# A change to a kernel

A Trainium2 kernel in raw Bass. Each change is traced through the code before it is run; then its result is given, and at the end why.

## The inputs

From the reference program:

~~~python
kernel_name = 'mk_conv_seq_d2_conv_nchw512_8b27bb'
~~~

The reference program's inputs, by name, type and shape:

~~~text
x: float32 [1, 512, 64, 64]
L0_conv_gn_w: float32 [512]
L0_conv_gn_b: float32 [512]
L0_conv_wq: float32 [512, 512]
L0_conv_bq: float32 [512]
L0_conv_wk: float32 [512, 512]
L0_conv_bk: float32 [512]
L0_conv_wv: float32 [512, 512]
L0_conv_bv: float32 [512]
L0_conv_wo: float32 [512, 512]
L0_conv_bo: float32 [512]
L1_conv_w_qkv: float32 [1536, 512]
L1_conv_w_dw: float32 [1536, 1, 5, 5]
L1_conv_w_pw: float32 [192, 8, 8]
L1_conv_w_proj: float32 [512, 1024]
L1_conv_bn_gamma: float32 [512]
L1_conv_bn_beta: float32 [512]
~~~

## The kernel

This version passes the check below. Parts that the changes do not touch are left out, as marked.

~~~python
from contextlib import ExitStack
import concourse.bass as bass
from concourse import mybir
F32 = mybir.dt.float32
F32R = mybir.dt.float32r
ALU = mybir.AluOpType
ACT = mybir.ActivationFunctionType
AX = mybir.AxisListType
P = 128
C = 512
IMG = 64
N = IMG * IMG
KC = C // P
BANK = 512
CHUNKS = N // BANK
GN_GROUP = 16
GN_EPS = 1e-6
HEADS = 16
HD = C // HEADS
SCALE = float(HD) ** -0.5
CREDIT = 8
def done(n):
    return n + CREDIT
class Scratch:
    def __init__(self, nc):
        self.qh = nc.dram_tensor("scratch_qh", (C, N), F32, kind="Internal").ap()
        self.ql = nc.dram_tensor("scratch_ql", (C, N), F32, kind="Internal").ap()
        self.kh = nc.dram_tensor("scratch_kh", (C, N), F32, kind="Internal").ap()
        self.kl = nc.dram_tensor("scratch_kl", (C, N), F32, kind="Internal").ap()
        self.num = nc.dram_tensor("scratch_num", (2, GROUPS, P, N), F32, kind="Internal").ap()
# ... lines 31 to 37 stand in the diff
            return ctx.enter_context(nc.sbuf_tensor(name, shape, dt))
        def sem(name):
            return ctx.enter_context(nc.semaphore(name))
        xs = sb("a_x", [P, KC, N])
        w = {r: sb(f"a_w{r}", [P, KC, C]) for r in "qkv"}
        par = sb("a_par", [P, KC, 4])
# ... lines 44 to 58 left out
        ps = [ctx.enter_context(nc.psum_tensor(f"a_ps{i}", [P, BANK], F32)) for i in range(8)]
# ... lines 60 to 79 left out
        def _(sp):
# ... lines 81 to 87 left out
            with sp.Fori(0, CHUNKS // 2) as i:
                for b in range(2):
                    n = i * 2 + b
                    for r, (hi_d, lo_d) in enumerate(((scr.qh, scr.ql), (scr.kh, scr.kl))):
# ... lines 92 to 99 left out
        def _(dve):
# ... lines 101 to 117 left out
            def affine(norm):
# ... lines 119 to 123 left out
                dve.tensor_tensor(spread[:], dev[:], mv[:, :, 1], ALU.add).then_inc(spread_ready, 1)
                dve.wait_ge(gsum, 2 * norm + 2)
                dve.tensor_scalar(var[:], ps[1][:, 0:KC], GN_EPS, None, ALU.add).then_inc(var_ready, 1)
# ... lines 127 to 130 left out
                link(dve.tensor_scalar(tmp[:], tmp[:], -0.5, 1.5, ALU.mult, ALU.add))
# ... lines 132 to 137 left out
            link(dve.tensor_tensor(mv[:, :, 0], tmp[:], aff[:, 0, 1, :], ALU.add))
# ... lines 139 to 142 left out
            for at in (slice(0, BANK), slice(BANK, N)):
                for k in range(KC):
                    dve.tensor_scalar(xs[:, k, at], xs[:, k, at], aff[:, 0, 0, k:k + 1],
                                      aff[:, 0, 1, k:k + 1], ALU.mult, ALU.add).then_inc(qn_ready, 1)
            with dve.Fori(0, CHUNKS // 2) as i:
                for b in range(2):
                    n = i * 2 + b
                    for m in range(8):
# ... lines 151 to 156 left out
                        dve.scalar_tensor_tensor(low[:, r, t, :], ps[g % 8][:], bias,
                                                 high[:, r, t, :].bitcast(F32), ALU.add,
                                                 ALU.subtract).then_inc(low_done, 1)
                    for t in range(4):
                        g = b * TILES + 8 + t
                        dve.wait_ge(mm_done, done(n * TILES + 8 + t + 1))
                        dve.tensor_tensor(v_tok[:, n * 4 + t, :], ps[g % 8][:], bv_rows[:],
                                          ALU.add).then_inc(v_done, 1)
        @block.scalar
        def _(act):
# ... lines 167 to 173 left out
            def normalise(n, b):
                for k in range(KC):
                    last = act.activation(vn[:, b, k, :], xs[:, k, bass.ds(n * BANK, BANK)], ACT.Identity,
                                          bias=aff[:, 1, 1, k:k + 1], scale=aff[:, 1, 0, k:k + 1])
                last.then_inc(vn_ready, 1)
            def pair(i, final):
# ... lines 180 to 195 left out
            with act.Fori(0, CHUNKS // 2 - 1) as i:
                pair(i, False)
            pair(CHUNKS // 2 - 1, True)
        @block.tensor
        def _(pe):
# ... lines 201 to 210 left out
            with pe.Fori(0, CHUNKS // 2) as i:
                for b in range(2):
                    n = i * 2 + b
                    for m in range(TILES):
# ... lines 215 to 223 left out
                        elif m >= 8:
                            pe.wait_ge(low_done, done(n * 8 + m - 8 + 1))
                        r, t = m // 4, m % 4
                        for k in range(KC):
                            if r == 0:
                                lhs, rhs = w["q"][:, k, t * P:(t + 1) * P], xs[:, k, bass.ds(n * BANK, BANK)]
                            elif r == 1:
# ... lines 231 to 235 left out
def stage_attention(nc, x, scr, v_tok, x1, x_in, ident_d):
    UNIT = 1024
    UNITS = N // UNIT
    KT = N // P
    PAIRS = KT // 2
    HS = 2 * KT
    OCT = 8
    OCTS = KT // OCT
    ADDS = 5
    SUMS = 3 * HD
# ... lines 246 to 252 stand in the diff
    TURNS = HEADS // HEADS_PER_TURN
    ALL = HEADS * UNITS
    PBUF = 2 * OCT
# ... lines 256 to 261 stand in the diff
            return ctx.enter_context(nc.sbuf_tensor(name, shape, dt))
        def pb(name, shape):
            return ctx.enter_context(nc.psum_tensor(name, shape, F32))
        def sem(name):
            return ctx.enter_context(nc.semaphore(name))
        kst = sb("b_kst", [P, 2, N], F32R)
        qst = sb("b_qst", [P, QBUF, UNIT], F32R)
        vst = sb("b_vst", [P, 2, KT, HD])
        prob = sb("b_prob", [P, PBUF, UNIT])
        sums = sb("b_sums", [P, 2, 2, UNIT])
        ones = sb("b_ones", [P, 1])
        mx = sb("b_mx", [P, 2, QT, CHUNKS])
        mtop = sb("b_mtop", [P, QT])
# ... lines 275 to 286 stand in the diff
        v_in = sem("b_v_in")
        shift_in = sem("b_shift_in")
        scored = sem("b_scored")
        exped = sem("b_exped")
        times_v_done = sem("b_times_v_done")
        dve_added = sem("b_dve_added")
        pool_added = sem("b_pool_added")
        den_done = sem("b_den_done")
        max_mm = sem("b_max_mm")
        max_read = sem("b_max_read")
        top_ready = sem("b_top_ready")
        turned = sem("b_turned")
        shift_high = sem("b_shift_high")
        shift_low = sem("b_shift_low")
        out_read = sem("b_out_read")
        den_read = sem("b_den_read")
        out_stored = sem("b_out_stored")
        den_stored = sem("b_den_stored")
        counted = (*k_in, *q_in, v_in, shift_in, scored, exped, times_v_done, dve_added, pool_added,
                   den_done, max_mm, max_read, top_ready, turned, shift_high, shift_low, out_read, den_read, out_stored,
                   den_stored)
        heads = {n: a.rearrange("(h d) n -> h d n", d=HD) for n, a in
                 (("qh", scr.qh), ("ql", scr.ql), ("kh", scr.kh), ("kl", scr.kl))}
# ... lines 310 to 331 stand in the diff
            return isinstance(u, int) and u == n
        def back(bank, n, period):
            return next(d for d in range(1, period) if bank((n - d) % period) == bank(n))
        def units(i):
            for par in range(HEADS_PER_TURN):
                for c in range(UNITS):
                    head = i * HEADS_PER_TURN + par
                    yield head * UNITS + c, head, par, c
        @block.sync
        def _(sp):
            for s in counted:
                sp.sem_inc(s, MAX_CREDIT if s in (max_mm, max_read) else CREDIT)
            sp.dma_start(ident[:], ident_d).then_inc(consts, 16)
            def load_k(head, par):
                for row, name in ((0, "kh"), (HD, "kl"), (2 * HD, "kh")):
                    sp.dma_start(kst[row:row + HD, par, :].bitcast(F32), heads[name][head]).then_inc(k_in[par], 16)
            def load_q(head, c, b):
                for row, name in ((0, "qh"), (HD, "qh"), (2 * HD, "ql")):
                    sp.dma_start(qst[row:row + HD, b, :].bitcast(F32),
                                 heads[name][head, :, c * UNIT:(c + 1) * UNIT]).then_inc(q_in[b], 16)
            def load_shift(u, b):
                sp.wait_ge(shift_low, done(u + 1))
                for half, row in ((0, mhigh), (1, mlow)):
                    sp.dma_start(qst[SUMS + half:SUMS + half + 1, b, :].bitcast(F32).rearrange(
                        "o (t j) -> o t j", j=P),
                        row[:].bitcast(F32)).then_inc(shift_in, 16)
            def store(u, head, c):
                sp.wait_ge(out_read, done(u + 1))
                for half in (1, 0):
# ... lines 361 to 371 stand in the diff
                sp.dma_start(x1[:, :, at], x.rearrange("(k p) n -> p k n", p=P)[:, :, at]).then_inc(x_in, 16)
            load_k(0, 0)
            load_q(0, 0, 0)
            load_q(0, 1, 1)
            load_k(1, 1)
            load_q(0, 2, 2)
            load_shift(0, 0)
            def turn(i, first, final):
# ... lines 380 to 386 stand in the diff
                    if c == 0 and not (first and par == 0) and not (final and par == 1):
# ... lines 388 to 402 stand in the diff
                p = prob[:, b * OCT:(b + 1) * OCT, :]
                a_, b_ = sums[:, b, 0, :], sums[:, b, 1, :]
                pool.wait_ge(den_done, done(g - 1))
                pool.wait_ge(exped, done((g * OCT + 2) * 2))
                pool.tensor_tensor(a_, p[:, 0, :], p[:, 1, :], ALU.add).then_inc(pool_added, 1)
                for n, (acc, step) in enumerate(((a_, 2), (a_, 3), (b_, 6), (b_, 7))):
                    pool.wait_ge(pool_added, done(g * ADDS + n + 1))
                    pool.wait_ge(exped, done((g * OCT + step + 1) * 2))
                    if n == 2:
                        pool.wait_ge(dve_added, done(g + 1))
                    pool.tensor_tensor(acc, acc, p[:, step, :], ALU.add).then_inc(pool_added, 1)
            with pool.Fori(0, ALL * OCTS // 2) as j:
                for b in range(2):
                    eight_steps(j * 2 + b, b)
        def max_part(pair):
            n = (pair + EARLY) % PAIRS * PER_PAIR
# ... lines 419 to 436 stand in the diff
                pe.matmul(pscore[score_bank(hs)][:], kst[0:FULL, par, kt * P:(kt + 1) * P],
                          qst[0:FULL, b, at], start=True, stop=True).then_inc(scored, 1)
            def times_v(u, head, par, c, pair):
                if pair == 0:
                    pe.wait_ge(out_read, done(u))
                    if c == 0:
                        pe.wait_ge(v_in, done(head + 1))
                pe.wait_ge(exped, done(u * HS + (2 * pair + 2) * 2))
                for half in range(2):
                    for odd in range(2):
                        kt = 2 * pair + odd
                        row = (half * 2 + odd) * HD
                        mm = pe.matmul(pout[row:row + HD, :], vst[:, par, kt, :],
# ... lines 450 to 475 stand in the diff
                    behind = not (first and place == 0)
                    pe.wait_ge(shift_in, done((u + 1) * 32))
                    for pair in range(PAIRS):
                        ahead, products = max_part(pair)
                        target = place + ahead
                        if final and target >= TURN:
                            products = ()
                        t_par, t_buf = target // UNITS % 2, target % QBUF
                        if pair == PAIRS - EARLY and products:
# ... lines 485 to 494 stand in the diff
                                    times_v(u, head, par, c, old)
                                elif behind:
# ... lines 497 to 532 stand in the diff
            def unit(u, head, par, c, behind, values, shift):
                for kt in range(KT):
                    if kt % 2 == 0:
                        act.wait_ge(times_v_done, done(u * PAIRS + kt // 2 - PBUF // 2 + 1))
                    if kt % OCT == 0:
                        act.wait_ge(pool_added, done((u * OCTS + kt // OCT - 1) * ADDS))
                    for half in range(2):
                        hs = 2 * kt + half
                        act.wait_ge(scored, done(u * HS + hs + 1))
                        act.activation(prob[:, kt % PBUF, half * BANK:(half + 1) * BANK],
                                       pscore[score_bank(hs)][:], ACT.Exp,
# ... lines 544 to 600 stand in the diff
                    for pair in range(PAIRS):
                        ahead, products = max_part(pair)
                        if final and place + ahead >= TURN:
                            products = ()
                        shift = not (final and place == TURN - 1)
                        if pair == PAIRS - EARLY and shift:
                            top(u + 1, (place + 1) % 2)
                        for n in range(PER_PAIR):
                            if n == PER_PAIR - 1 and pair % (OCT // 2) == OCT // 2 - 1:
# ... lines 610 to 618 stand in the diff
def stage_output(nc, x1, x_in, chan_o, woT, ident_d, scr):
    R2 = 0.5 ** 0.5
    RING = 3
    WIDE = N // 2
    with ExitStack() as ctx:
        def sb(name, shape, dt=F32):
            return ctx.enter_context(nc.sbuf_tensor(name, shape, dt))
        def pb(name):
            return ctx.enter_context(nc.psum_tensor(name, [P, BANK], F32))
# ... lines 628 to 630 left out
        w_hi = sb("c_w_hi", [P, KC, C], F32R)
        w_lo = sb("c_w_lo", [P, KC, C], F32R)
        bo = sb("c_bo", [P, KC])
        bor = sb("c_bor", [P, KC])
        ident = sb("c_ident", [P, P])
        att = sb("c_att", [P, RING, KC, BANK])
# ... lines 637 to 643 stand in the diff
        sel = sb("c_sel", [P, CHUNKS, HEADS, HD], F32R)
        pinv = [pb(f"c_pinv{k}") for k in range(KC)]
        pout = [pb(f"c_pout{t}") for t in range(KC)]
        den_in = sem("c_den_in")
        ident_in = sem("c_ident_in")
        w_in = sem("c_w_in")
        att_in = [sem(f"c_att_in{r}") for r in range(RING)]
        chain = sem("c_chain")
# ... lines 652 to 659 left out
        att_low = sem("c_att_low")
        bor_ready = sem("c_bor_ready")
        scaled = sem("c_scaled")
        mm_done = sem("c_mm_done")
        added = sem("c_added")
# ... lines 665 to 672 stand in the diff
                if n >= RING:
                    sp.wait_ge(att_low, n - RING + 1)
                for s, dst in ((0, att), (1, odd)):
                    sp.dma_start(dst[:, r, :, :], scr.att[s].rearrange("(k h) d n -> (h d) k n", k=KC)[
                        :, :, at]).then_inc(att_in[r], 16)
# ... lines 678 to 681 left out
        def _(pe):
# ... lines 683 to 693 left out
            for n in range(CHUNKS):
                if n + 1 < CHUNKS:
                    lay_out(n + 1)
                for t in range(KC):
# ... lines 698 to 707 left out
                    for k in range(KC):
                        mm = pe.matmul(pout[t][:], w_hi[:, k, t * P:(t + 1) * P], att_lo[:, n % 2, k, :],
                                       start=False, stop=(k == KC - 1))
                    mm.then_inc(mm_done, 1)
        @block.scalar
        def _(act):
            act.wait_ge(ident_in, 16)
            rows = ident[:].rearrange("p (h n) -> p n h", n=CHUNKS)
            for n in range(CHUNKS):
                act.activation(sel[:, n, :, :], rows[:, n, :].unsqueeze(2).to_broadcast([P, HEADS, HD]),
                               ACT.Copy).then_inc(selected, 1)
            act.wait_ge(w_in, 32)
            act.activation(w_hi[:], w[:], ACT.Copy).then_inc(w_high, 1)
# ... lines 721 to 723 left out
            def scale(half):
                for k in range(KC):
                    at = x1[:, k, half * WIDE:(half + 1) * WIDE]
                    act.activation(at, at, ACT.Identity, bias=bor[:, k:k + 1], scale=R2).then_inc(scaled, 1)
            scale(0)
            for n in range(CHUNKS):
# ... lines 730 to 732 left out
                act.activation(att_hi[:, n % 2, :, :], att[:, n % RING, :, :], ACT.Copy).then_inc(att_high, 1)
                if n == 1:
                    scale(1)
        @block.vector
        def _(dve):
            def quotients(n):
                r = n % RING
                dve.wait_ge(att_in[r], (n // RING + 1) * 32)
                dve.tensor_tensor(att[:, r, :, :], att[:, r, :, :], odd[:, r, :, :], ALU.add).then_inc(joined, 1)
                dve.wait_ge(joined, n + 1)
                for k in range(KC):
                    dve.wait_ge(spread, n * KC + k + 1)
                    dve.tensor_tensor(att[:, r, k, :], att[:, r, k, :], pinv[k][:], ALU.mult).then_inc(divided, 1)
            def low(n):
                dve.wait_ge(att_high, n + 1)
                if n >= 2:
# ... lines 749 to 761 stand in the diff
            dve.tensor_tensor(w_lo[:], w[:], w_hi[:].bitcast(F32), ALU.subtract).then_inc(w_split, 1)
            low(0)
            for n in range(CHUNKS):
                if n + 1 < CHUNKS:
                    quotients(n + 1)
                if n * BANK % WIDE == 0:
                    dve.wait_ge(scaled, (n * BANK // WIDE + 1) * KC)
                for t in range(KC):
# ... lines 770 to 773 left out
                    dve.scalar_tensor_tensor(at, pout[t][:], R2, at, ALU.mult, ALU.add).then_inc(added, 1)
GH = 8
ROLES = 3
GROUPS = C // P
# ... lines 778 to 780 left out
HPG = P // GH
EPS_ATT = 1e-15
def stage_linear(nc, w_all, dw_all, pw_all, mask_d, heads_d, ident_d, scr, x1):
# ... lines 784 to 787 left out
    SUB = BANK // P
    K, V, Q = range(ROLES)
    LAG = {K: 1, V: 1, Q: 3}
    RING = 4
    OUT_RING = 4
    BLK = P // 4
# ... lines 794 to 806 left out
    number, before, latest = {}, {}, {}
    for s in range(STEPS):
        for kind in "xc":
            for i in posts_at[s][kind]:
                parts = (("num", 0), ("den", 1)) if role_of(i) == Q else (("tr", 1 if kind == "x" else 0),)
                for what, bank in parts:
                    n = len(number)
                    number[kind, i, what] = n
                    before[n] = latest.get(bank)
                    latest[bank] = n
    final = {(kind, i): number[kind, i, "den" if role_of(i) == Q else "tr"] for kind, i in PIECES}
    v_order = [p for s in range(STEPS) for p in times_at[s]]
    v_number = {p: n for n, p in enumerate(v_order)}
    q_order = sorted((p for p in PIECES if role_of(p[1]) == Q), key=lambda p: number[(*p, "den")])
    q_number = {p: n for n, p in enumerate(q_order)}
# ... lines 822 to 825 left out
    with ExitStack() as ctx:
        def sb(name, shape, dt=F32):
            return ctx.enter_context(nc.sbuf_tensor(name, shape, dt))
        def pb(name):
            return ctx.enter_context(nc.psum_tensor(name, [P, BANK], F32))
# ... lines 831 to 840 left out
        piece = {kind: sb(f"d_piece_{kind}", [P, RING, BANK]) for kind in "cx"}
# ... lines 842 to 847 left out
        den = sb("d_den", [HPG, OUT_RING, BANK])
# ... lines 849 to 851 left out
        ident = sb("d_ident", [P, P])
        pmain, pvk = pb("d_pmain"), pb("d_pvk")
        pdw = [pb(f"d_pdw{i}") for i in range(4)]
        ppost = [pb(f"d_ppost{i}") for i in range(2)]
        consts = sem("d_consts")
# ... lines 857 to 874 left out
        def _(sp):
            for dst, src in ((mask, mask_d), (hmask, heads_d), (ident, ident_d)):
                sp.dma_start(dst[:], src).then_inc(consts, 16)
            for r in range(4):
                at = slice(r * BLK, (r + 1) * BLK)
                sp.dma_start(maskq[at, :], mask_d[at, at]).then_inc(consts, 16)
# ... lines 881 to 889 left out
            def store(kind, i):
                q, n, at = q_number[kind, i], chunk_of(kind, i), part_of(kind)
                r = q % OUT_RING
                sp.wait_ge(post_read, number[kind, i, "den"] + 1)
                sp.dma_start(scr.num[at, group_of(i), :, n * BANK:(n + 1) * BANK],
                             num[:, r, :]).then_inc(stored[r], 16)
                sp.dma_start(scr.den[at, group_of(i), :, n * BANK:(n + 1) * BANK],
                             den[:, r, :]).then_inc(stored[r], 16)
# ... lines 898 to 910 left out
        def _(pool):
            pool.wait_ge(consts, 16 * 7)
# ... lines 913 to 924 left out
            def blocks(g, kind):
                at = part_of(kind)
                pool.wait_ge(vk_read, g * 2 + at + 1)
                if g:
                    i = ((g - 1) * ROLES + Q) * CHUNKS + CHUNKS - 1
                    pool.wait_ge(post_done, number[kind, i, "den"] + 1)
# ... lines 931 to 943 left out
        def _(pe):
            pe.wait_ge(consts, 16 * 7)
            pe.wait_ge(zeroed, 6)
            def conv1(i):
# ... lines 948 to 953 left out
                for k in range(KC):
                    mm = pe.matmul(pmain[:], w[:, b, k, :], x1[:, k, n * BANK:(n + 1) * BANK],
                                   start=(k == 0), stop=(k == KC - 1))
                mm.then_inc(c_done, 1)
            def conv5(T):
# ... lines 959 to 963 left out
                for tap in range(TAPN):
                    dy, dx = tap // TAPS, tap % TAPS
                    for r in range(4):
                        rows = slice(r * BLK, (r + 1) * BLK)
                        for c in range(SUPER):
                            y = (ALONE + c) * ROWS + dy
                            mm = pe.matmul(pdw[r][c * BLK:(c + 1) * BLK, :].rearrange("p (r c) -> p r c", c=IMG),
                                           wtap[rows, b, tap, :], ypad[rows, b, y:y + ROWS, dx:dx + IMG],
                                           start=(tap == 0), stop=(tap == TAPN - 1))
                mm.then_inc(burst_done, 1)
# ... lines 974 to 999 left out
            def times_k(kind, i):
# ... lines 1001 to 1003 left out
                first, end = i % CHUNKS == 0, i % CHUNKS == CHUNKS - 1
                if first and v:
                    pe.wait_ge(vk_read, group_of(i) * 2 + at)
                for s in range(SUB):
                    mm = pe.matmul(pvk[:, 0:P + 1], tk[:, (at * CHUNKS + n) * SUB + s, :], tv[kind][:, i % 2, s, :],
                                   start=(first and s == 0), stop=(end and s == SUB - 1))
                mm.then_inc(vk_done, 1)
# ... lines 1011 to 1025 left out
        def _(act):
# ... lines 1027 to 1029 left out
            def slot(kind, i):
                if i >= RING:
                    act.wait_ge(post_done, final[kind, i - RING] + 1)
                return piece[kind][:, i % RING, :]
            def read_conv1(i):
# ... lines 1035 to 1041 left out
                act.activation(slot("c", i), pmain[:], func(i)).then_inc(c_read, 1)
# ... lines 1043 to 1049 left out
            def read_mix(i):
                T, n = i // CHUNKS, chunk_of("x", i)
                act.wait_ge(l_done, T * ALONE + n + 1)
                act.activation(slot("x", i), pdw[n][:], func(i)).then_inc(x_read, 1)
            def read_post(kind, i):
                n, at, group = chunk_of(kind, i), part_of(kind), group_of(i)
                role = role_of(i)
                if role == Q:
# ... lines 1058 to 1061 left out
                    act.activation(num[:, r, :], ppost[0][:], ACT.Copy).then_inc(post_read, 1)
                    act.wait_ge(post_done, number[kind, i, "den"] + 1)
                    act.activation(den[:, r, :], ppost[1][0:HPG, :], ACT.Copy, bias=EPS_ATT).then_inc(post_read, 1)
# ... lines 1065 to 1067 left out
                if role == K:
# ... lines 1069 to 1071 left out
                    first = (at * CHUNKS + n) * SUB
                    act.activation(tk[:, first:first + SUB, :], src, ACT.Copy).then_inc(post_read, 1)
                else:
# ... lines 1075 to 1079 left out
                    act.activation(tv[kind][:, i % 2, :, 0:P], src, ACT.Copy).then_inc(post_read, 1)
            def read_vk(kind, i):
# ... lines 1082 to 1085 left out
                act.activation(vks[:], pvk[:, 0:P + 1], ACT.Copy).then_inc(vk_read, 1)
# ... lines 1087 to 1102 left out
        def _(dve):
# ... lines 1104 to 1107 left out
            for T in range(TILES):
# ... lines 1109 to 1114 left out
                for tap in range(TAPN):
                    dy, dx = tap // TAPS, tap % TAPS
                    src = ypad[:, b, dy:dy + ALONE * ROWS, dx:dx + IMG]
                    if tap == 0:
                        add = dve.tensor_scalar(acc, src, dw[:, b, tap:tap + 1], None, ALU.mult)
                    else:
                        dve.wait_ge(dlink, T * TAPN + tap)
                        add = dve.scalar_tensor_tensor(acc, src, dw[:, b, tap:tap + 1], acc, ALU.mult, ALU.add)
                    add.then_inc(dlink, 1)
def stage_project(nc, wprojT, chan_bn, scr, x1, out):
# ... lines 1125 to 1127 left out
    with ExitStack() as ctx:
        def sb(name, shape, dt=F32):
            return ctx.enter_context(nc.sbuf_tensor(name, shape, dt))
# ... lines 1131 to 1133 left out
        par = sb("f_par", [P, KC, 2])
# ... lines 1135 to 1137 left out
        dens = proj[:, 0:2, :]
# ... lines 1139 to 1145 left out
        ps = [ctx.enter_context(nc.psum_tensor(f"f_ps{i}", [P, BANK], F32)) for i in range(8)]
        den_in = [sem(f"f_den_in{i}") for i in range(2)]
# ... lines 1148 to 1165 left out
        def _(sp):
            for s in (*num_in, *rden_in, divided, mm_done, copied, measured):
                sp.sem_inc(s, CREDIT)
            def store_inverse(n, b):
                at = bass.ds(n * BANK, BANK)
                sp.wait_ge(inverted, n + 1)
                sp.dma_start(scr.rden[:, at], dens[:, 1, at]).then_inc(inv_out[b], 16)
            for s, at in zip(den_in, (slice(0, BANK), slice(BANK, N))):
                sp.dma_start(dens[:, 0, at], scr.den.rearrange("a g h n -> (a g h) n")[:, at]).then_inc(s, 16)
            sp.dma_start(w[:], wprojT.rearrange("(m p) o -> p m o", p=P)).then_inc(w_in, 16)
            sp.dma_start(par[:], chan_bn).then_inc(w_in, 16)
            def turn(i, final):
                for b in range(2):
# ... lines 1179 to 1184 left out
                    for part in range(2):
                        sp.wait_ge(divided, done(n * 2 + part - 1))
                        for g in range(GROUPS):
                            row = (part * GROUPS + g) * HPG
                            sp.dma_start(rden[:, part, g, :], scr.rden[row:row + HPG, at].unsqueeze(1)
                                         .to_broadcast([HPG, GH, BANK])).then_inc(rden_in[part], 16)
# ... lines 1191 to 1204 left out
        def _(pe):
            pe.wait_ge(w_in, 32)
            with pe.Fori(0, CHUNKS // 2) as i:
                for b in range(2):
                    n = i * 2 + b
                    for t in range(KC):
# ... lines 1211 to 1213 left out
                        for m in range(MS):
                            mm = pe.matmul(ps[b * KC + t][:], w[:, m, t * P:(t + 1) * P], num[:, b, m, :],
                                           start=(m == 0), stop=(m == MS - 1))
                        mm.then_inc(mm_done, 1)
        @block.scalar
        def _(act):
            with act.Fori(0, CHUNKS // 2) as i:
                for b in range(2):
                    n = i * 2 + b
                    for t in range(KC):
                        act.wait_ge(mm_done, done(n * KC + t + 1))
                        act.activation(proj[:, t, bass.ds(n * BANK, BANK)], ps[b * KC + t][:],
                                       ACT.Copy).then_inc(copied, 1)
# ... lines 1227 to 1229 left out
            for t in range(KC):
                for h in range(2):
                    at = proj[:, t, h * HALF:(h + 1) * HALF]
                    act.activation(at, at, ACT.Identity, bias=coef[:, 1, t:t + 1],
                                   scale=coef[:, 0, t:t + 1]).then_inc(scaled, 1)
        @block.vector
        def _(dve):
# ... lines 1237 to 1242 left out
            def invert(n):
                at = slice(n * BANK, (n + 1) * BANK)
                if n < 2:
                    dve.wait_ge(den_in[n], 16)
                dve.reciprocal(dens[:, 1, at], dens[:, 0, at]).then_inc(inverted, 1)
            def divide(n, b):
                for part in range(2):
                    if part == 0:
                        dve.wait_ge(num_in[b], done(16 * (n // 2 + 1)))
                    dve.wait_ge(rden_in[part], done(64 * (n + 1)))
                    at = num[:, b, part * GROUPS:(part + 1) * GROUPS, :]
                    dve.tensor_tensor(at, at, rden[:, part, :, :], ALU.mult).then_inc(divided, 1)
# ... lines 1255 to 1272 left out
            dve.tensor_scalar(var[:], mv[:, :, 1], BN_EPS, None, ALU.add).then_inc(var_ready, 1)
# ... lines 1274 to 1282 left out
            for t in range(KC):
                for h in range(2):
                    dve.wait_ge(scaled, t * 2 + h + 1)
                    at = slice(h * HALF, (h + 1) * HALF)
                    dve.tensor_tensor(proj[:, t, at], proj[:, t, at], x1[:, t, at], ALU.add).then_inc(summed, 1)
def conv_seq(nc, x, chan, wqT, wkT, wvT, bv, bo, woT, w_all, dw_all, pw_all, wprojT, chan_bn,
             group_mean, mask, hmask, ident, out):
    scr = Scratch(nc)
    with nc.sbuf_tensor("v_tok", [P, N // P, C], F32) as v_tok, nc.semaphore("x_in") as x_in:
# ... lines 1292 to 1297 left out
def kernel(**inputs):
# ... lines 1299 to 1330 left out
    for name, v in arrays.items():
        v = np.ascontiguousarray(v)
        ins[f"in_{name}"] = v
        args.append(nc.dram_tensor(f"in_{name}", v.shape, mybir.dt.from_np(v.dtype), kind="ExternalInput").ap())
# ... lines 1335 to 1338 left out
~~~

## The check

Each version is built for the chip and then run in the instruction-level simulator with its race detector on. The run must end, and the outputs must be finite and agree with the reference within bounds. A version can fail by a data race, a semaphore race, a deadlock, NaN or inf, wrong values, a read of memory that it has not written, or a refusal by the build. The simulator fills memory that was never written with NaN and refuses most reads of bytes that still belong to an earlier tile.

## Change 1, to the kernel above

~~~diff
--- before.py
+++ after.py
@@ -31,7 +31,7 @@
         self.den = nc.dram_tensor("scratch_den", (2, GROUPS, HPG, N), F32, kind="Internal").ap()
         self.rden = nc.dram_tensor("scratch_rden", (2 * GROUPS * HPG, N), F32, kind="Internal").ap()
         self.att = nc.dram_tensor("scratch_att", (2, HEADS, HD, N), F32, kind="Internal").ap()
-        self.att_den = nc.dram_tensor("scratch_att_den", (HEADS, 2, N), F32, kind="Internal").ap()
+        self.att_den = nc.dram_tensor("scratch_att_den", (HEADS, 4, 2, N), F32, kind="Internal").ap()
 def stage_qkv(nc, x, chan, wqT, wkT, wvT, bv, group_mean, scr, v_tok):
     with ExitStack() as ctx:
         def sb(name, shape, dt=F32):
@@ -246,7 +246,7 @@
     FULL = SUMS + 2
     QT = UNIT // P
     MAXES = QT * CHUNKS
-    SLOTS = MAXES + 1
+    RING = 4
     MAX_CREDIT = 16 * MAXES
     HEADS_PER_TURN = 2
     TURN = HEADS_PER_TURN * UNITS
@@ -256,6 +256,7 @@
     QBUF = 4
     EARLY = 2
     PER_PAIR = MAXES // PAIRS
+    AHEAD = MAXES + EARLY * PER_PAIR
     T_AT = PER_PAIR
     with ExitStack() as ctx:
         def sb(name, shape, dt=F32):
@@ -275,12 +276,11 @@
         mhigh = sb("b_mhigh", [QT, P], F32R)
         mlow = sb("b_mlow", [QT, P], F32R)
         outn = sb("b_outn", [P, BANK])
-        outd = sb("b_outd", [P, BANK])
+        outd = sb("b_outd", [P, 2, BANK])
         ident = sb("b_ident", [P, P])
         pscore = [pb(f"b_pscore{i}", [P, BANK]) for i in range(3)]
-        pmax = [pb(f"b_pmax{i}", [P, BANK]) for i in range(3)]
+        pmax = [pb(f"b_pmax{i}", [P, BANK]) for i in range(RING)]
         pout = pb("b_pout", [P, BANK])
-        pden = pb("b_pden", [P, BANK])
         consts = sem("b_consts")
         k_in = [sem(f"b_k_in{i}") for i in range(2)]
         q_in = [sem(f"b_q_in{i}") for i in range(QBUF)]
@@ -310,22 +310,49 @@
         block = ctx.enter_context(nc.Block())
         def score_bank(hs):
             return 1 if hs == HS - 1 else hs % 3
-        def max_bank(slot):
-            return slot % 3
-        def place_of(u, m):
-            return m if m < T_AT and not is_unit(u, 0) else m + 1
-        def bank_free(eng, u, m):
-            here = place_of(u, m)
-            there = here - back(max_bank, here, SLOTS)
-            if is_unit(u, 0):
-                if m >= 3:
-                    eng.wait_ge(max_read, maxima(m - 2))
-            elif there == T_AT:
-                eng.wait_ge(shift_low, done(u))
-            elif there < 0:
-                eng.wait_ge(max_read, maxima(u * MAXES + there + 1))
+        USES = []
+        for pair in range(PAIRS):
+            USES += [("max", PER_PAIR * pair + n, pair) for n in range(PER_PAIR - 1)]
+            if pair % (OCT // 2) == OCT // 2 - 1:
+                USES.append(("den", pair // (OCT // 2), pair))
+            USES.append(("max", PER_PAIR * pair + PER_PAIR - 1, pair))
+            if pair == PAIRS - EARLY:
+                USES.append(("turn", 0, pair))
+        PLACE = {use[:2]: j for j, use in enumerate(USES)}
+        assert len(USES) % RING == 1 and UNITS == RING
+        START = [("max", m) for m in range(MAXES + T_AT)] + [("turn", 0)]
+        START += [("max", m) for m in range(MAXES + T_AT, AHEAD)]
+        def bank_of(c, kind, n):
+            return (c + PLACE[kind, n]) % RING
+        def start_bank(j):
+            return (j - len(START)) % RING
+        def await_read(eng, u, kind, n):
+            if kind == "max":
+                eng.wait_ge(max_read, maxima(AHEAD + u * MAXES + n + 1))
+            elif kind == "den":
+                eng.wait_ge(den_read, done(u * OCTS + n))
             else:
-                eng.wait_ge(max_read, maxima(u * MAXES + (there if there < T_AT else there - 1) + 1))
+                eng.wait_ge(shift_low, done(u + 2))
+        def await_start(eng, j):
+            kind, n = START[j]
+            if kind == "max":
+                eng.wait_ge(max_read, maxima(n + 1))
+            else:
+                eng.wait_ge(shift_low, done(1))
+        def bank_free(eng, u, kind, n):
+            j = PLACE[kind, n] - RING
+            while True:
+                if j < 0:
+                    if is_unit(u, 0):
+                        return await_start(eng, j + len(START))
+                    u, j = u - 1, j + len(USES)
+                kind, n, pair = USES[j]
+                absent = (kind == "den" and n == 0 and is_unit(u, 0)
+                          or kind == "max" and (is_unit(u, ALL - 1) or is_unit(u, ALL - 2) and pair >= PAIRS - EARLY)
+                          or kind == "turn" and is_unit(u, ALL - 1))
+                if not absent:
+                    return await_read(eng, u, kind, n)
+                j -= RING
         def maxima(n):
             return n + MAX_CREDIT
         def is_unit(u, n):
@@ -361,11 +388,12 @@
                     at = c * UNIT + half * BANK
                     sp.dma_start(scr.att[:, head, :, at:at + BANK],
                                  outn[half * 2 * HD:(half + 1) * 2 * HD, :]).then_inc(out_stored, 16)
-                sp.wait_ge(den_read, done(u + 1))
+            def store_den(u, head, c, o):
+                sp.wait_ge(den_read, done(u * OCTS + o + 1))
                 for half in (1, 0):
                     at = c * UNIT + half * BANK
-                    sp.dma_start(scr.att_den[head, :, at:at + BANK],
-                                 outd[half * 2 * HD:(half + 1) * 2 * HD:HD, :]).then_inc(den_stored, 16)
+                    sp.dma_start(scr.att_den[head, o, :, at:at + BANK],
+                                 outd[half * 2 * HD:(half + 1) * 2 * HD:HD, o % 2, :]).then_inc(den_stored, 16)
             def load_x(part):
                 sp.wait_ge(v_in, done(HEADS))
                 at = slice(part * UNIT, (part + 1) * UNIT)
@@ -380,7 +408,9 @@
                 for u, head, par, c in units(i):
                     place = par * UNITS + c
                     if not (first and place == 0):
-                        store(u - 1, head if c else head - 1, (c - 1) % UNITS)
+                        old = (u - 1, head if c else head - 1, (c - 1) % UNITS)
+                        store_den(*old, OCTS - 2)
+                        store(*old)
                     sp.wait_ge(scored, done(u * HS))
                     if not (final and place + 3 >= TURN):
                         load_q(i * HEADS_PER_TURN + (place + 3) // UNITS, (place + 3) % UNITS, (place + 3) % QBUF)
@@ -388,15 +418,21 @@
                         load_k(head + 1, 1 - par)
                     if final and 2 <= place < 6:
                         load_x(place - 2)
+                    if not (first and place == 0):
+                        store_den(*old, OCTS - 1)
+                    for o in range(OCTS - 2):
+                        store_den(u, head, c, o)
                     if not (final and place == TURN - 1):
                         load_shift(u + 1, (place + 1) % QBUF)
             turn(0, True, False)
             with sp.Fori(1, TURNS - 1) as i:
                 turn(i, False, False)
             turn(TURNS - 1, False, True)
+            store_den(ALL - 1, HEADS - 1, UNITS - 1, OCTS - 2)
             store(ALL - 1, HEADS - 1, UNITS - 1)
+            store_den(ALL - 1, HEADS - 1, UNITS - 1, OCTS - 1)
             sp.wait_ge(out_stored, done(ALL * 32))
-            sp.wait_ge(den_stored, done(ALL * 32))
+            sp.wait_ge(den_stored, done(ALL * OCTS * 32))
         @block.gpsimd
         def _(pool):
             def eight_steps(g, b):
@@ -419,18 +455,15 @@
             return (1 if pair < PAIRS - EARLY else 2), range(n, n + PER_PAIR)
         @block.tensor
         def _(pe):
-            pe.wait_ge(consts, 16 + 4)
-            def max_product(u, m, par, b):
+            pe.wait_ge(consts, 16 + 3)
+            def max_product(bank, m, par, b):
                 t, j = m // CHUNKS, m % CHUNKS
-                bank_free(pe, u, m)
-                pe.matmul(pmax[max_bank(place_of(u, m))][:], qst[0:SUMS, b, t * P:(t + 1) * P],
+                pe.matmul(pmax[bank][:], qst[0:SUMS, b, t * P:(t + 1) * P],
                           kst[0:SUMS, par, j * BANK:(j + 1) * BANK], start=True,
                           stop=True).then_inc(max_mm, 1)
-            def transpose_shift(u):
+            def transpose_shift(bank, u):
                 pe.wait_ge(top_ready, done(u + 1))
-                if not is_unit(u, ALL - 1):
-                    pe.wait_ge(max_read, maxima((u + 1) * MAXES + T_AT - 3 + 1))
-                pe.transpose(pmax[max_bank(T_AT)][0:QT, 0:P], mtop[:], ident[:]).then_inc(turned, 1)
+                pe.transpose(pmax[bank][0:QT, 0:P], mtop[:], ident[:]).then_inc(turned, 1)
             def scores(u, hs, par, b):
                 kt, at = hs // 2, slice(hs % 2 * BANK, (hs % 2 + 1) * BANK)
                 pe.wait_ge(exped, done(u * HS + hs - back(score_bank, hs, HS) + 1))
@@ -450,26 +483,26 @@
                                        prob[:, kt % PBUF, half * BANK:(half + 1) * BANK],
                                        start=(pair == 0), stop=(pair == PAIRS - 1))
                 mm.then_inc(times_v_done, 1)
-            def denominators(u, o):
-                if o == 0:
-                    pe.wait_ge(den_read, done(u))
+            def denominators(bank, u, o):
                 pe.wait_ge(pool_added, done((u * OCTS + o + 1) * ADDS))
                 for half in range(2):
                     for s in range(2):
                         row = (half * 2 + s) * HD
-                        mm = pe.matmul(pden[row:row + 1, :], ones[:],
+                        mm = pe.matmul(pmax[bank][row:row + 1, :], ones[:],
                                        sums[:, o % 2, s, half * BANK:(half + 1) * BANK],
-                                       start=(o == 0), stop=(o == OCTS - 1))
+                                       start=True, stop=True)
                 mm.then_inc(den_done, 1)
             pe.wait_ge(q_in[0], done(48))
             pe.wait_ge(k_in[0], done(48))
-            for m in range(MAXES):
-                max_product(0, m, 0, 0)
-            pe.wait_ge(q_in[1], done(48))
-            for m in range(EARLY * PER_PAIR):
-                if m == T_AT:
-                    transpose_shift(0)
-                max_product(1, m, 0, 1)
+            for j, (kind, n) in enumerate(START):
+                if j == MAXES:
+                    pe.wait_ge(q_in[1], done(48))
+                if j >= RING:
+                    await_start(pe, j - RING)
+                if kind == "turn":
+                    transpose_shift(start_bank(j), 0)
+                else:
+                    max_product(start_bank(j), n % MAXES, 0, n // MAXES)
             def turn(i, first, final):
                 for u, head, par, c in units(i):
                     place = par * UNITS + c
@@ -485,10 +518,14 @@
                             pe.wait_ge(q_in[t_buf], done((i * (TURN // QBUF) + target // QBUF + 1) * 48))
                             if target % UNITS == 0:
                                 pe.wait_ge(k_in[t_par], done((i + target // TURN + 1) * 48))
+                        def one_maximum(n):
+                            if products:
+                                bank_free(pe, u, "max", PER_PAIR * pair + n)
+                                max_product(bank_of(c, "max", PER_PAIR * pair + n), products[n], t_par, t_buf)
                         for part in range(4):
                             scores(u, 4 * pair + part, par, place % QBUF)
-                            for m in products[part:part + 1] if part < 3 else ():
-                                max_product(u + ahead, m, t_par, t_buf)
+                            if part < 3:
+                                one_maximum(part)
                         if pair % 2:
                             for old in (pair - 3, pair - 2):
                                 if old >= 0:
@@ -497,36 +534,35 @@
                                     times_v(u - 1, head, par if c else 1 - par, (c - 1) % UNITS, PAIRS + old)
                         if pair % (OCT // 2) == OCT // 2 - 1:
                             o = pair // (OCT // 2)
-                            if o:
-                                denominators(u, o - 1)
-                            elif behind:
-                                denominators(u - 1, OCTS - 1)
-                        for m in products[3:]:
-                            max_product(u + ahead, m, t_par, t_buf)
+                            if o or behind:
+                                bank_free(pe, u, "den", o)
+                                denominators(bank_of(c, "den", o), u if o else u - 1, (o - 1) % OCTS)
+                        one_maximum(3)
                         if pair == PAIRS - EARLY and not (final and place == TURN - 1):
-                            transpose_shift(u + 1)
+                            bank_free(pe, u, "turn", 0)
+                            transpose_shift(bank_of(c, "turn", 0), u + 1)
             turn(0, True, False)
             with pe.Fori(1, TURNS - 1) as i:
                 turn(i, False, False)
             turn(TURNS - 1, False, True)
             for pair in (PAIRS - 2, PAIRS - 1):
                 times_v(ALL - 1, HEADS - 1, 1, UNITS - 1, pair)
-            denominators(ALL - 1, OCTS - 1)
+            bank_free(pe, ALL, "den", 0)
+            denominators(bank_of(0, "den", 0), ALL - 1, OCTS - 1)
         @block.scalar
         def _(act):
             def read_out(u):
                 act.wait_ge(times_v_done, done((u + 1) * PAIRS))
                 act.wait_ge(out_stored, done(u * 32))
                 act.activation(outn[:], pout[:], ACT.Copy).then_inc(out_read, 1)
-            def read_den(u):
-                act.wait_ge(den_done, done((u + 1) * OCTS))
-                act.wait_ge(den_stored, done(u * 32))
-                act.activation(outd[:], pden[:], ACT.Copy).then_inc(den_read, 1)
-            def high_shift(u):
+            def read_den(bank, u, o):
+                act.wait_ge(den_done, done(u * OCTS + o + 1))
+                act.wait_ge(den_stored, done((u * OCTS + o - 1) * 32))
+                act.activation(outd[:, o % 2, :], pmax[bank][:], ACT.Copy).then_inc(den_read, 1)
+            def high_shift(bank, u):
                 act.wait_ge(turned, done(u + 1))
                 act.wait_ge(shift_in, done(u * 32))
-                act.activation(mhigh[:], pmax[max_bank(T_AT)][0:QT, 0:P], ACT.Copy,
-                               scale=-1.0).then_inc(shift_high, 1)
+                act.activation(mhigh[:], pmax[bank][0:QT, 0:P], ACT.Copy, scale=-1.0).then_inc(shift_high, 1)
             def copy_v(head, par):
                 act.activation(vst[:, par, :, :], v_tok[:, :, bass.ds(head * HD, HD)],
                                ACT.Copy).then_inc(v_in, 1)
@@ -544,57 +580,60 @@
                                        scale=SCALE).then_inc(exped, 1)
                     if behind and kt == 4:
                         read_out(u - 1)
-                    if behind and kt == OCT + 2:
-                        read_den(u - 1)
+                    if kt % OCT == 0:
+                        g = kt // OCT - 2
+                        if g >= 0 or behind:
+                            where = bank_of(c, "den", g + 1) if kt else bank_of((c - 1) % UNITS, "den", OCTS - 1)
+                            read_den(where, u if g >= 0 else u - 1, g % OCTS)
                     if values and kt == OCT + 4:
                         act.wait_ge(times_v_done, done(head * UNITS * PAIRS))
                         copy_v(head + 1, 1 - par)
                     if shift and kt == 2 * (PAIRS - EARLY) + 1:
-                        high_shift(u + 1)
+                        high_shift(bank_of(c, "turn", 0), u + 1)
             def turn(i, first, final):
                 for u, head, par, c in units(i):
                     place = par * UNITS + c
                     unit(u, head, par, c, not (first and place == 0),
                          c == 1 and not (final and par == HEADS_PER_TURN - 1), not (final and place == TURN - 1))
             copy_v(0, 0)
-            high_shift(0)
+            high_shift(start_bank(MAXES + T_AT), 0)
             turn(0, True, False)
             with act.Fori(1, TURNS - 1) as i:
                 turn(i, False, False)
             turn(TURNS - 1, False, True)
+            read_den(bank_of(UNITS - 1, "den", OCTS - 1), ALL - 1, OCTS - 2)
             read_out(ALL - 1)
-            read_den(ALL - 1)
+            read_den(bank_of(0, "den", 0), ALL - 1, OCTS - 1)
         @block.vector
         def _(dve):
-            def read_max(u, m, b):
+            def read_max(bank, u, m, b):
                 t, j = m // CHUNKS, m % CHUNKS
                 dve.wait_ge(max_mm, maxima(u * MAXES + m + 1))
-                dve.tensor_reduce(mx[:, b, t, j:j + 1], pmax[max_bank(place_of(u, m))][:], AX.X, ALU.max).then_inc(max_read, 1)
+                dve.tensor_reduce(mx[:, b, t, j:j + 1], pmax[bank][:], AX.X, ALU.max).then_inc(max_read, 1)
             def top(u, b):
                 dve.wait_ge(max_read, maxima((u + 1) * MAXES))
                 dve.wait_ge(turned, done(u))
                 dve.tensor_reduce(mtop[:], mx[:, b], AX.X, ALU.max).then_inc(top_ready, 1)
-            def low_shift(u):
+            def low_shift(bank, u):
                 dve.wait_ge(shift_high, done(u + 1))
                 dve.wait_ge(shift_in, done(u * 32))
-                dve.scalar_tensor_tensor(mlow[:], pmax[max_bank(T_AT)][0:QT, 0:P], -1.0, mhigh[:].bitcast(F32),
+                dve.scalar_tensor_tensor(mlow[:], pmax[bank][0:QT, 0:P], -1.0, mhigh[:].bitcast(F32),
                                          ALU.mult, ALU.subtract).then_inc(shift_low, 1)
             def add(g, b):
                 dve.wait_ge(den_done, done(g - 1))
                 dve.wait_ge(exped, done((g * OCT + 6) * 2))
                 dve.tensor_tensor(sums[:, b, 1, :], prob[:, b * OCT + 4, :], prob[:, b * OCT + 5, :],
                                   ALU.add).then_inc(dve_added, 1)
-            dve.memset(pden[:], 0.0).then_inc(consts, 1)
             dve.memset(ones[:], 1.0).then_inc(consts, 1)
             for par in range(2):
                 dve.memset(kst[SUMS:P, par, :].bitcast(F32), 1.0).then_inc(consts, 1)
-            for m in range(MAXES):
-                read_max(0, m, 0)
-            top(0, 0)
-            for m in range(EARLY * PER_PAIR):
-                read_max(1, m, 1)
-                if m == T_AT:
-                    low_shift(0)
+            for j, (kind, n) in enumerate(START):
+                if j == MAXES:
+                    top(0, 0)
+                if kind == "max":
+                    read_max(start_bank(j), n // MAXES, n % MAXES, n // MAXES)
+                if j == MAXES + T_AT + 1:
+                    low_shift(start_bank(MAXES + T_AT), 0)
             def turn(i, final):
                 for u, head, par, c in units(i):
                     place = par * UNITS + c
@@ -610,9 +649,9 @@
                                 o = pair // (OCT // 2)
                                 add(u * OCTS + o, o % 2)
                             if products:
-                                read_max(u + ahead, products[n], (place + ahead) % 2)
+                                read_max(bank_of(c, "max", PER_PAIR * pair + n), u + ahead, products[n], (place + ahead) % 2)
                             if n == 0 and pair == PAIRS - EARLY + 1 and shift:
-                                low_shift(u + 1)
+                                low_shift(bank_of(c, "turn", 0), u + 1)
             with dve.Fori(0, TURNS - 1) as i:
                 turn(i, False)
             turn(TURNS - 1, True)
@@ -637,7 +676,7 @@
         odd = sb("c_odd", [P, RING, KC, BANK])
         att_hi = sb("c_att_hi", [P, 2, KC, BANK], F32R)
         att_lo = sb("c_att_lo", [P, 2, KC, BANK], F32R)
-        dens = sb("c_dens", [P, 2, BANK])
+        dens = sb("c_dens", [P, 8, BANK])
         inv = sb("c_inv", [P, BANK])
         inv_hi = sb("c_inv_hi", [P, BANK], F32R)
         inv_lo = sb("c_inv_lo", [P, BANK], F32R)
@@ -665,8 +704,9 @@
         block = ctx.enter_context(nc.Block())
         @block.sync
         def _(sp):
-            for s in range(2):
-                sp.dma_start(dens[:, s, :], scr.att_den[:, s, :].rearrange("h (a n) -> h a n", n=BANK)).then_inc(den_in, 16)
+            for s in range(8):
+                sp.dma_start(dens[:, s, :], scr.att_den[:, s // 2, s % 2, :].rearrange(
+                    "h (a n) -> h a n", n=BANK)).then_inc(den_in, 16)
             sp.dma_start(ident[:], ident_d).then_inc(ident_in, 16)
             for n in range(CHUNKS):
                 r, at = n % RING, slice(n * BANK, (n + 1) * BANK)
@@ -749,13 +789,15 @@
                     dve.wait_ge(mm_done, (n - 1) * KC)
                 dve.tensor_tensor(att_lo[:, n % 2, :, :], att[:, n % RING, :, :], att_hi[:, n % 2, :, :].bitcast(F32),
                                   ALU.subtract).then_inc(att_low, 1)
-            dve.wait_ge(den_in, 32)
-            dve.tensor_tensor(dens[:, 0, :], dens[:, 0, :], dens[:, 1, :], ALU.add).then_inc(chain, 1)
-            dve.wait_ge(chain, 1)
+            dve.wait_ge(den_in, 16 * 8)
+            for step, half in enumerate((4, 2, 1)):
+                dve.tensor_tensor(dens[:, 0:half, :], dens[:, 0:half, :], dens[:, half:2 * half, :],
+                                  ALU.add).then_inc(chain, 1)
+                dve.wait_ge(chain, step + 1)
             dve.reciprocal(inv[:], dens[:, 0, :]).then_inc(chain, 1)
-            dve.wait_ge(chain, 2)
+            dve.wait_ge(chain, 4)
             dve.tensor_copy(inv_hi[:], inv[:]).then_inc(chain, 1)
-            dve.wait_ge(chain, 3)
+            dve.wait_ge(chain, 5)
             dve.tensor_tensor(inv_lo[:], inv[:], inv_hi[:].bitcast(F32), ALU.subtract).then_inc(inv_ready, 1)
             quotients(0)
             dve.wait_ge(w_high, 1)
~~~

### Trace

1. The diff in order.
- `att_den` grows to (HEADS, 4, 2, N). `SLOTS` and `pden` go, `RING = 4` and `AHEAD` come, `pmax` has 4 banks, and `outd` is [P, 2, BANK].
- `max_bank`, `place_of` and the old `bank_free` become `USES`, `PLACE`, `START`, `bank_of`, `await_read`, `await_start` and a new `bank_free`.
- SP: `store_den` per octet, and a final `den_stored` wait of `ALL * OCTS * 32`.
- PE: `consts` wait 16 + 3, bank arguments, `denominators` with start and stop both True, and a tail `bank_free(pe, ALL, "den", 0)`.
- ACT: `read_den(bank, u, o)` at each `kt % OCT == 0`.
- DVE: bank arguments, and the `pden` memset removed.
- Output stage: `dens` has 8 planes, with eight loads and a three-step tree.

2. Constants: KT = 32, PAIRS = 16, OCTS = 4, UNITS = 4, ALL = 64, QT = 8, MAXES = 64, PER_PAIR = 4, AHEAD = 72. PSUM holds 3 + 4 + 1 = 8 banks, which fits. `USES` has 64 + 4 + 1 = 69 entries, and 69 % 4 = 1, so the assert holds. `START` has 73 entries; its last bank is (72 − 73) % 4 = 3 and unit 0 starts at bank 0. The rotation is continuous.

3. Removed memset: are all partitions of a den bank written before `pmax[bank][:]` is read? The den matmuls write rows 0, 32, 64 and 96 only. Every bank was earlier filled on 128 partitions by `max_product`, so the other rows hold finite old values, and SP stores only the four rows. `consts` receives 16 from ident, 1 from ones and 2 from kst: 19 = 16 + 3. Closed.

4. Do four start=True matmuls in one bank disturb each other? Each row lies in its own 32-partition quadrant, and the Trainium skill's PSUM page limits the clearing to the bank × written quadrants. Nothing accumulates across octets now. Closed.

5. Den banks in ACT. At kt = 0 the read is group (u−1, 2) from the previous unit's den 3; at 8 it is (u−1, 3) from den 0; at 16 it is (u, 0) from den 1; at 24 it is (u, 1) from den 2. PE writes `(o - 1) % OCTS` into den o, so these match. `den_read` after use den n of unit u is u·4 + n, which is what `await_read` asks.

6. Could PE and ACT lock in mid-run? den 0 sits at place 15, and max 18 at place 19 reuses its bank. PE issues scores 16 and 17 (kt = 8) before max 18, so ACT can exponentiate kt = 8 and read den 0. The turn sits at place 63 and den 3 at 67; ACT's `high_shift` at kt = 29 needs only scores issued in pair 14. `top` waits for (u+2)·64 maxima, and 72 + 64u + 56 exist before pair 14. No cycle here.

7. The outd ring. Let n = u·4 + o. ACT: `act.wait_ge(den_stored, done((u * OCTS + o - 1) * 32))`, meaning stores 0 to n−2 are complete; then it writes slot o % 2. SP: `sp.wait_ge(den_read, done(u * OCTS + o + 1))`, then two DMAs, each adding 16 to the one `den_stored`. Can another store fill that count?
- n = 2: ACT wants 32. Store 0 contributes 32, but store 1 needs only `den_read` of 2, which ACT has already given before it arrives at read 2. Up to 64 increments can therefore be outstanding or landed.
- Does SP hold store 1 until store 0 lands? Between `store_den(u, head, c, 0)` and `store_den(u, head, c, 1)` stands only the `den_read` wait. Read 1's own wait is done(0), already met by the credit.
- Middle, n = 9: ACT wants 256, while stores 0 to 8 may supply 288. Store 8 may follow store 7 with only its `den_read` wait between them, which does not say that store 7 landed.
- Last, n = 255: 254·32 = 8128 is wanted, and 8160 may be issued.

8. Can queue order close step 7? The skill's DMA page says completion is not FIFO per issuing engine, and that with two DMAs in flight on one semaphore a wait for the earlier count can pass through the later one's increments; it calls for one semaphore per in-flight slot. The old code waited `done(u * 32)` with exactly u stores issued, so no later store could contribute. Here the later store can. Slot n−2 could be overwritten while its store still reads it. The neighbouring rings use per-slot semaphores: `q_in[b]`, `att_in[r]`, `stored[r]`. This one does not. It is a wait that different increments can meet, from the first units on.

9. The tail: `bank_free(pe, ALL, "den", 0)`. PLACE is 15, so j = 11, which is not below 0, and USES[11] is ("max", 11, 2) with u = 64. `absent` tests only u = 63 and u = 62 for maxima, so it is False. `await_read` asks for `maxima(72 + 64 * 64 + 12)` = 4180 plus credit. Only 64·64 = 4096 maxima are ever read. PE would wait here for ever, and ACT's last `read_den` and SP's last store with it. This comes after all 64 units.

10. Output stage: `att_den[:, s // 2, s % 2, :]` covers 8 planes, and 16·8 is the full count. The tree adds 4, 2, then 1 planes with chain waits 1, 2, 3; the reciprocal reaches 4 and the copy 5. The in-place operands match exactly. Sound.

11. The trace finds two faults. The shared `den_stored` count is ambiguous from read 2 of unit 0's groups, near the start of attention, whatever the timing of the stores. The tail wait is an unconditional hang, but it is reached only after the last unit. The race detector should meet the ambiguous wait first; if it treats one queue's stores as ordered, the hang remains. The forecast is a semaphore race, with deadlock as the close alternative.

Verdict before the run: it fails with a semaphore race (chance of passing: 3 in 100).

### Result

The version was refused by the build.

~~~text
AssertionError: ran out of SBUF while allocating tensor b_ident (dt.float32[128, 128]); need 512B, have 288B (base=229056, top=229344)
  line 1378, in kernel: conv_seq(nc, *args, out.rearrange("b c h w -> (b c) (h w)"))
  line 1336, in conv_seq: stage_attention(nc, x, scr, v_tok, x1, x_in, ident)
  line 280, in stage_attention: ident = sb("b_ident", [P, P])
  line 263, in sb: return ctx.enter_context(nc.sbuf_tensor(name, shape, dt))
~~~

## Trying a fix

At b_ident the allocator has 288B, from base 229056 to top 229344, and needs 512B, so it is 224B short. The change widened outd from [P, BANK] to [P, 2, BANK], or 2048B to 4096B per partition; before, 1824B were left over after ident. A repair must return at least 224B. One outd slot does, and it keeps the octet stores and the four-bank rotation. Read g must then wait for stores 0 to g-1, which is done(g * 32). Store g follows read g, so no later store can fill that count; this also cures the ambiguity of step 7. Step 9's tail hang is separate and would hide behind the refusal: the maxima of unit ALL do not exist, and absent has to say so.

~~~diff
--- before.py
+++ after.py
@@ -277,5 +277,5 @@
         mlow = sb("b_mlow", [QT, P], F32R)
         outn = sb("b_outn", [P, BANK])
-        outd = sb("b_outd", [P, 2, BANK])
+        outd = sb("b_outd", [P, BANK])
         ident = sb("b_ident", [P, P])
         pscore = [pb(f"b_pscore{i}", [P, BANK]) for i in range(3)]
@@ -349,5 +349,6 @@
                 kind, n, pair = USES[j]
                 absent = (kind == "den" and n == 0 and is_unit(u, 0)
-                          or kind == "max" and (is_unit(u, ALL - 1) or is_unit(u, ALL - 2) and pair >= PAIRS - EARLY)
+                          or kind == "max" and (is_unit(u, ALL) or is_unit(u, ALL - 1)
+                                                or is_unit(u, ALL - 2) and pair >= PAIRS - EARLY)
                           or kind == "turn" and is_unit(u, ALL - 1))
                 if not absent:
@@ -394,5 +395,5 @@
                     at = c * UNIT + half * BANK
                     sp.dma_start(scr.att_den[head, o, :, at:at + BANK],
-                                 outd[half * 2 * HD:(half + 1) * 2 * HD:HD, o % 2, :]).then_inc(den_stored, 16)
+                                 outd[half * 2 * HD:(half + 1) * 2 * HD:HD, :]).then_inc(den_stored, 16)
             def load_x(part):
                 sp.wait_ge(v_in, done(HEADS))
@@ -558,6 +559,6 @@
             def read_den(bank, u, o):
                 act.wait_ge(den_done, done(u * OCTS + o + 1))
-                act.wait_ge(den_stored, done((u * OCTS + o - 1) * 32))
-                act.activation(outd[:, o % 2, :], pmax[bank][:], ACT.Copy).then_inc(den_read, 1)
+                act.wait_ge(den_stored, done((u * OCTS + o) * 32))
+                act.activation(outd[:], pmax[bank][:], ACT.Copy).then_inc(den_read, 1)
             def high_shift(bank, u):
                 act.wait_ge(turned, done(u + 1))
~~~

Attention ends with 1824B free. SP issues each octet's store before any wait on a later ACT read, so the stricter wait closes no cycle. The tail search now falls back to den 1 of unit 63, whose read gives den_read 253, at kt = 16 of that unit. The main new risk is space in the output stage, where dens grew by 12288B: the printed tensors, with w and x1 likely sized as supposed, leave about 1300B. A hidden ordering fault is the remaining doubt. Chance of passing: 84 in 100.

The patched version passed the check.

The run confirms that `stage_attention` and the output stage fit, and that the one-slot count and the new tail wait pass together; the hunks were not run apart, nor the version on a chip. The forecast guessed at `w` and `x1` in left-out lines. The patch cures the refusal. It gives up the second `outd` slot, so a copy no longer overlaps the store before it.

## Why change 1 failed

The rule that decides is capacity: the Trainium skill's SBUF page leaves about 208 KiB per partition, about 212,800 bytes, beside the descriptor scratch. The printed shapes of `stage_attention`, with `v_tok` and `ident`, already come to 213028 before any padding. Before the change the single-slot `outd` kept the sum 2048 bytes lower, inside that limit.

On a chip. The build refuses this version, so no program exists and nothing reaches a chip.

The trace in hindsight. No step visited the SBUF total. Step 1 recorded "`outd` is [P, 2, BANK]", and step 2 added up only PSUM ("3 + 4 + 1 = 8 banks, which fits"). Room for 2048 more bytes was assumed.

Step 11 forecast a semaphore race, with a deadlock as the alternative, and did not consider a refusal. That forecast is false, and so is its sentence that the race detector should meet the ambiguous wait first: nothing was simulated. No run reached either fault, so neither was shown by a message. The ambiguity in steps 7 and 8 does follow from `done((u * OCTS + o - 1) * 32)`: the increments of the next store are ordered neither after the wait nor after the ones that it counts. The patched version waits for `done((u * OCTS + o) * 32)`, and the next store cannot start before that read, so its increments come after the wait.

Step 9's arithmetic, 4180 against 4096 maxima, also holds. The patched version adds `is_unit(u, ALL)` to the test for absent maxima, so the search goes back to a use that does occur.

To carry over. When a change makes an SBUF buffer larger, add every live tensor of that stage in bytes per partition, outer ones such as `v_tok` and the DMA scratch included, before tracing semaphores.
